# A change to a kernel

A Trainium2 kernel in raw Bass. Each change is traced through the code before it is run; then its result is given, and at the end why.

## The inputs

From the reference program:

~~~python
kernel_name = 'mk_hybrid_d1_jaxref_r4_7a97df'
~~~

The reference program's inputs, by name, type and shape:

~~~text
L0_attn_a_x: float32 [8, 512, 256]
L0_attn_a_c_attn_w: float32 [768, 256]
L0_attn_a_c_attn_b: float32 [768]
L0_attn_a_q2l_w: float32 [32, 16]
L0_attn_a_q2l_b: float32 [32]
L0_attn_a_kv2l_w: float32 [32, 16]
L0_attn_a_kv2l_b: float32 [32]
L0_attn_a_l2o_w: float32 [16, 32]
L0_attn_a_l2o_b: float32 [16]
L0_attn_a_wqk_w: float32 [32, 32]
L0_attn_a_wqk_b: float32 [32]
L0_attn_a_cproj_w: float32 [256, 256]
L0_attn_a_cproj_b: float32 [256]
L0_attn_b_gamma: float32 [256]
L0_attn_b_beta: float32 [256]
L0_attn_b_in_w: float32 [256, 1024]
L0_attn_b_conv_w: float32 [512, 4]
L0_attn_b_conv_b: float32 [512]
L0_attn_b_xproj_w: float32 [512, 96]
L0_attn_b_dt_w: float32 [64, 512]
L0_attn_b_dt_b: float32 [512]
L0_attn_b_A_log: float32 [512, 16]
L0_attn_b_D_skip: float32 [512]
L0_attn_b_conv_w_b: float32 [512, 4]
L0_attn_b_conv_b_b: float32 [512]
L0_attn_b_xproj_w_b: float32 [512, 96]
L0_attn_b_dt_w_b: float32 [64, 512]
L0_attn_b_dt_b_b: float32 [512]
L0_attn_b_A_log_b: float32 [512, 16]
L0_attn_b_D_skip_b: float32 [512]
L0_attn_b_merge_w: float32 [1024, 512]
L0_attn_b_out_w: float32 [512, 256]
L0_ffn_w_gate: float32 [704, 256]
L0_ffn_w_up: float32 [704, 256]
L0_ffn_w_down: float32 [256, 704]
~~~

## The kernel

This version passes the check below. Parts that the changes do not touch are left out, as marked.

~~~python
from contextlib import ExitStack
from itertools import chain
import numpy as np
import concourse.bass as bass
from concourse import mybir
from concourse.alu_op_type import AluOpType as ALU
ACT = mybir.ActivationFunctionType
AX = mybir.AxisListType
F32 = mybir.dt.float32
BF16 = mybir.dt.bfloat16
I32 = mybir.dt.int32
P = 128
B, T, C = 8, 512, 256
TT = T // P
CK = C // P
H, HD, L = 16, 16, 32
HPC = P // HD
HL = H * L
MT = HL // P
F = 704
FT = (F + P - 1) // P
FR = F - (FT - 1) * P
FH = F // 2
BLK = 16
# ... lines 25 to 31 stand in the diff
NU = NP * NQ
# ... lines 33 to 39 stand in the diff
NEG = -1e30
MAGIC = 1.5 * 2.0 ** 22
EXPONENT = 0x7F800000
LEAST, MOST = -1e-22, 1e25
TIE = 1.0 - 2.0 ** -22
EXP_SET = "natural_log_exp_and_others"
class Steps:
    def __init__(self, sem, known):
        self.sem, self.known = sem, known
        self.n = 0
        self.names = {}
    def mark(self, *name):
        self.n += 1
        if name:
            self.names[name] = self.n
        return 1
    def at(self, *name):
        return self.known.get(name, 1)
# ... lines 58 to 61 left out
    order, at, ready_t, ready_p = [], {}, {}, {}
# ... lines 63 to 87 left out
STEPS, HEAD_AT = attention_steps()
NS = len(STEPS)
LAST = [HEAD_AT[t, H - 1] for t in range(TT)]
RING = {i: n for n, i in enumerate(i for i in range(NS) if STEPS[i][0] == "S")}
# ... lines 92 to 96 left out
    return i
def earlier(i, n):
    return BY_RING.get(RING[i] - n, -1)
# ... lines 100 to 116 stand in the diff
    if b >= 1:
        stages += ["ffn2"]
    if b + 1 < B:
        stages += ["lat", "att", "ffn1", "early", "late"]
    out = [n for s in stages for n in VISITS[s]]
    assert len(out) <= 2 * NU, len(out)
    return out + [0] * (2 * NU - len(out))
# ... lines 124 to 129 left out
def hybrid_block(nc, known, d, out):
    with ExitStack() as ctx:
# ... lines 132 to 154 left out
        w_in = sb("w_in", [P, CK, 2 * DI])
        w_conv = sb("w_conv", [P, 2, DT, DC])
        b_conv = sb("b_conv", [P, 2, DT])
        w_x = sb("w_x", [P, 2, DT, XD])
        w_dt = sb("w_dt", [DR, 2, DI])
        b_dt = sb("b_dt", [P, 2, DT])
        neg_a = sb("neg_a", [P, 2, DT, DS])
        d_skip = sb("d_skip", [P, 2, DT])
        w_merge = sb("w_merge", [P, 2 * DT, DI])
# ... lines 164 to 180 left out
        def area(*shape, start=None, rows=P):
            if start is not None:
                place[0] = start
            n = int(np.prod(shape))
            a = place[0]
            place[0] += n
            assert place[0] <= ARENA, place[0]
            v = arena[0:rows, a:a + n]
            if len(shape) == 2:
                v = v.rearrange("p (a b) -> p a b", b=shape[1])
            if len(shape) == 3:
                v = v.rearrange("p (a b c) -> p a b c", b=shape[1], c=shape[2])
            return v
        ycat = area(2 * DT, T, start=0)
        soft = area(4, T)
        zt = soft[:, 3]
# ... lines 197 to 200 left out
        xT, xh, xq = area(CK, T), area(TT, C), area(TT, C)
        W = place[0]
        lat = [area(MT, T, start=W), area(MT, T)]
        val = area(TT * C + HD)
        at_cs = place[0]
        cs, sn = area(2, T), area(2, T)
        pr, prT = area(2, T, start=at_cs), area(3, T)
        yT, einv_wide = area(T, start=at_xT), area(T)
        qz = area(MT, 4, P)
        qnx = [area(2 * C, start=W), area(2 * C)]
        sg, hh, qn, qm = area(F), area(F), area(F), area(F)
# ... lines 212 to 222 stand in the diff
        rows_gu = area(2 * F * CK)
        rows_d = area(CK * F)
        qk17, bq17 = area(2, 2 * L, rows=17), area(3 * H, rows=17)
        kv2l_a, l2oT, mt17 = area(17, rows=L), area(HD, rows=L), area(HD, rows=17)
        lob = area(HD, rows=1)
        rep16, heads_of = area(P, rows=HD), area(HPC)
        bd, bdv = [area(HPC, 2 * L), area(HPC, 2 * L)], area(HPC, HD)
        a_log = area(2, DT * DS)
        psum = ctx.enter_context(nc.psum_tensor("banks", [P, 8, T], F32))
        rows_bc = scratch("rows_bc", (B, 2, 2 * DS, T))
        kept_x = scratch("kept_x", (B, P, TT, C))
        kept_zs = scratch("kept_zs", (B, P, DT, T))
        kept_xc = scratch("kept_xc", (B, 2, P, DT, T))
        kept_z = scratch("kept_z", (B, 2, P, DT, T))
        s_fold, s_mid, s_w = sem("fold_weights_loaded"), sem("front_weights_loaded"), sem("weights_loaded")
        s_xin, s_out = sem("x_loaded"), sem("out_stored")
        s_rows = [sem("b_c_rows_stored_0"), sem("b_c_rows_stored_1")]
        s_kept_x, s_kept_zs = sem("residual_stored"), sem("gate_stored")
        s_kept_xc = [sem("xc_stored_0"), sem("xc_stored_1")]
        s_kept_z = [sem("dt_input_stored_0"), sem("dt_input_stored_1")]
        s_x, s_yg = sem("residual_loaded"), sem("gate_loaded")
        s_zt = sem("dt_input_loaded")
# ... lines 245 to 247 left out
        V = Steps(sem("vector_steps"), known.get("V", {}))
        A = Steps(sem("scalar_steps"), known.get("A", {}))
        E = Steps(sem("tensor_steps"), known.get("E", {}))
        G = Steps(sem("gpsimd_steps"), known.get("G", {}))
# ... lines 252 to 306 left out
        def weight_rows(i):
            return rows_gu[:, i * F:i * F + F] if i < 2 * CK else rows_d[:, (i - 2 * CK) * F:(i - 2 * CK) * F + F]
# ... lines 309 to 313 left out
            return (3 + 4 * w + 2 * h + k) % 8
        def unit(K):
            b, k = divmod(K, NU)
# ... lines 317 to 325 stand in the diff
            return (SB[0], SB[1]) if j in (0, 2, 4, 5, 6) else (SB[2], SB[3])
        LAT_AT = (4, 6, 8, 10, 12, 15, 18, 20)
        def prep_bank(m):
            return SB[(2 + m) % 4]
        def dt_bank(m):
            return (SB[0], SB[1], SB[3], SB[2])[m]
# ... lines 332 to 336 left out
        def _(sp):
# ... lines 338 to 342 left out
                sp.dma_start(dst, src, allow_slow_non_contiguous=True).then_inc(s_mid, 16)
            for dst, src in loads:
                sp.dma_start(dst, src, allow_slow_non_contiguous=True).then_inc(s_w, 16)
# ... lines 346 to 355 stand in the diff
                            sp.wait_ge(s_kept_zs, done)
                            for s in range(2):
                                sp.wait_ge(s_kept_xc[s], done)
                                sp.wait_ge(s_kept_z[s], done)
# ... lines 360 to 362 left out
                            sp.dma_start(xin[:, :, :], x_dram[n]).then_inc(s_xin, 16)
                        if c is not None:
# ... lines 365 to 370 stand in the diff
            def latents(n):
                for v in range(LAT_N):
                    if v == 3 and n >= 2:
                        store_out(n - 2)
                    yield
            def prep(n):
                for v in range(PREP_N):
# ... lines 378 to 396 stand in the diff
                if c is not None:
                    yield from idle(FFN_N)
                if n is not None:
                    yield from latents(n)
                    yield from idle(ATT_N + FFN_N)
                    yield from prep(n)
# ... lines 403 to 410 stand in the diff
                b, p = divmod(g, NP)
                s, m = divmod(p, DT)
                if g >= 2:
                    sp.wait_ge(V.sem, V.at("ycat", g - 2))
# ... lines 415 to 424 left out
            def spread_c(K):
# ... lines 426 to 431 left out
                elif K >= CS:
                    sp.wait_ge(V.sem, V.at("hc", K - CS, 1))
# ... lines 434 to 440 stand in the diff
            for K in range(CS):
                spread_c(K)
            for K in range(BS, BS + 2):
                spread_b(K)
            load_z(1)
            for b in range(B):
                visits = pace(b)
                side = beside(b - 1 if b >= 1 else None, b + 1 if b + 1 < B else None)
                for k in range(NU):
                    K = b * NU + k
                    g, q = divmod(K, NQ)
                    advance(side, visits[2 * k])
                    if K + BS + 2 < NK:
                        spread_b(K + BS + 2)
                    if K + CS < NK:
                        spread_c(K + CS)
                    if q == 0 and g + 1 < NG:
# ... lines 458 to 463 stand in the diff
            sp.wait_ge(s_out, 16 * B)
        @block.vector
        def _(v):
# ... lines 467 to 470 left out
            def scales(amax_, s):
                after(V.n)
                v.tensor_scalar(s, amax_, 1.0 / 6.0, 1e-12, ALU.mult, ALU.max).then_inc(V.sem, V.mark())
# ... lines 474 to 484 left out
            def magic(qm_):
                after(V.n)
                v.tensor_scalar(qm_, qm_, 1.0, MAGIC, ALU.max, ALU.mult).then_inc(V.sem, V.mark())
            def add_magic(qn_, qm_):
                after(V.n)
                v.tensor_tensor(qn_, qn_, qm_, ALU.add).then_inc(V.sem, V.mark())
# ... lines 491 to 495 left out
            def moments(w):
                after(V.n)
                v.tensor_tensor(moment[:, w, 0], stats[:, w, :, 1], stats[:, w, :, 4], ALU.add).then_inc(V.sem, V.mark())
                v.tensor_tensor(moment[:, w, 1], stats[:, w, :, 1], stats[:, w, :, 4], ALU.subtract
                                ).then_inc(V.sem, V.mark())
                v.tensor_tensor(moment[:, w, 2], stats[:, w, :, 2], stats[:, w, :, 5], ALU.add).then_inc(V.sem, V.mark())
                after(V.n)
                v.tensor_scalar(less_mean[:, w], moment[:, w, 0], -0.5, None, ALU.mult).then_inc(V.sem, V.mark())
                v.scalar_tensor_tensor(moment[:, w, 3], moment[:, w, 1], 0.25, moment[:, w, 1], ALU.mult, ALU.mult
                                       ).then_inc(V.sem, V.mark())
            def variance(w, *name):
# ... lines 507 to 510 left out
                v.tensor_scalar(ve[:, w], var[:, w], EPS, None, ALU.add).then_inc(V.sem, V.mark("var", *name))
            def merge(c, n):
                for i in range(MERGE_N):
# ... lines 514 to 523 left out
                    if c is not None:
                        if i in (3, 6, 8, 11):
                            j = (3, 6, 8, 11).index(i)
                            v.wait_ge(E.sem, E.at("merged", c, j))
                            if j == 0:
                                v.wait_ge(s_yg, 16 * (c + 1))
                            v.tensor_tensor(yg[:, j], yg[:, j], psum[:, SB[j]], ALU.mult
                                            ).then_inc(V.sem, V.mark("yg", c, j))
                        if 13 <= i < 13 + TT:
                            t = i - 13
                            v.wait_ge(E.sem, E.at("mamba", c, t))
                            if t == 0:
                                v.wait_ge(s_x, 16 * (c + 1))
# ... lines 537 to 542 left out
            def ffn(b, f):
                for i in range(FFN_N):
# ... lines 545 to 561 left out
                    for t in range(TT):
                        d = i - tile_at(t)
                        if d == 5:
                            v.wait_ge(E.sem, E.at("up", b, f, t))
                            v.wait_ge(A.sem, A.at("silu", b, f, t))
                            v.tensor_tensor(hh.rearrange("p (a b) -> p a b", b=FH),
                                            sg.rearrange("p (a b) -> p a b", b=FH),
                                            psum[:, SB[2]:SB[3] + 1, 0:FH], ALU.mult).then_inc(V.sem, V.mark("h", b, f, t))
# ... lines 570 to 585 left out
                        if d == 18:
                            v.wait_ge(E.sem, E.at("down", b, f, t))
                            v.tensor_tensor(x[:, t], x[:, t], psum[:, SB[4], 0:C], ALU.add
                                            ).then_inc(V.sem, V.mark("ffn_out", b, f, t))
                        if d == 19 and f == 0:
                            v.wait_ge(V.sem, V.at("ffn_out", b, f, t))
                            tile_stats(1, x[:, t], t)
                    yield
            def latents(n):
                for i in range(LAT_N):
                    for j, first in enumerate(LAT_AT):
                        w, m = divmod(j, MT)
                        for r, (to, table) in enumerate(((cs, cos), (sn, sin))):
                            if i == first + 1 + r:
                                v.wait_ge(E.sem, E.at("lat_ps", n, j, r))
                                if j >= 2:
                                    v.wait_ge(G.sem, G.at("lat", n, j - 2))
# ... lines 603 to 607 left out
            def attention(n):
                for i in range(ATT_N):
                    if 0 <= i - 1 < NS:
# ... lines 611 to 618 left out
                        if kind == "T":
                            v.wait_ge(E.sem, E.at("einvT", n, t))
                            v.wait_ge(A.sem, A.at("yT", n, t))
                            v.tensor_tensor(yT, yT, psum[:, bank], ALU.mult).then_inc(V.sem, V.mark("divided", n, t))
                        if kind == "P":
                            v.wait_ge(E.sem, E.at("proj", n, t))
                            if t == 0 and n >= 2:
                                v.wait_ge(s_out, 16 * (n - 1))
# ... lines 627 to 638 left out
            def prep(n):
                for i in range(PREP_N):
# ... lines 641 to 643 left out
                    if i == 2:
                        v.wait_ge(G.sem, G.at("rstd", n, "prep"))
                        v.tensor_tensor(ve3[:, :], rstd[:, 1], rstd[:, 1], ALU.mult).then_inc(V.sem, V.mark())
                        after(V.n)
# ... lines 648 to 668 stand in the diff
                if c is not None:
                    yield from ffn(c, 1)
                if n is not None:
# ... lines 672 to 675 left out
            def make_ycat(g):
# ... lines 677 to 679 left out
                if p == 0 and b >= 1:
                    v.wait_ge(E.sem, E.at("merged", b - 1, DT - 1))
                v.scalar_tensor_tensor(ycat[:, p], xcr[:, g % 2], d_skip[:, s, m:m + 1], psum[:, YB],
                                       ALU.mult, ALU.add).then_inc(V.sem, V.mark("ycat", g))
# ... lines 684 to 693 left out
            v.tensor_scalar(qk17[:, :, L:2 * L:2], qk17[:, :, 1:L:2], -1.0, None, ALU.mult).then_inc(V.sem, V.mark())
# ... lines 695 to 708 left out
            v.tensor_tensor(bdv, psum[:, 2, 0:HD].unsqueeze(1).to_broadcast([P, HPC, HD]),
                            heads_of.unsqueeze(2).to_broadcast([P, HPC, HD]), ALU.mult).then_inc(V.sem, V.mark("bdv"))
# ... lines 711 to 732 left out
            for b in range(B):
                visits = pace(b)
                side = beside(b - 1 if b >= 1 else None, b + 1 if b + 1 < B else None)
                for k in range(NU):
# ... lines 737 to 739 left out
                    for e in range(2):
# ... lines 741 to 746 left out
                        v.tensor_tensor_scan(products if e == 1 and shared(K) else factors, factors, products, 0.0,
                                             ALU.mult, ALU.add).then_inc(V.sem, V.mark("scan", K, e))
# ... lines 749 to 761 left out
        def _(g):
# ... lines 763 to 769 left out
            def merge(c, n):
# ... lines 771 to 800 left out
                                                    ).then_inc(G.sem, G.mark("lat", n, j))
# ... lines 802 to 833 left out
                                                ).then_inc(G.sem, G.mark("residual", n))
# ... lines 835 to 846 left out
                nc.gpsimd.tensor_tensor(soft[:, 1], soft[:, 1], soft[:, 3], ALU.add).then_inc(G.sem, G.mark("soft_sum", p))
# ... lines 848 to 915 left out
        def _(a):
            def copy(dst, src, *name):
                nc.scalar.activation(dst, src, ACT.Copy).then_inc(A.sem, A.mark(*name))
            def normalize(w, src, dst, t, *name):
                nc.scalar.activation(dst[:, t], src[:, t], ACT.Identity, bias=shift[:, w, t:t + 1],
                                     scale=rstd[:, w, t:t + 1]).then_inc(A.sem, A.mark(*name))
            def ffn(b, f):
                for i in range(FFN_N):
# ... lines 924 to 932 left out
                    for t in range(TT):
                        d = i - tile_at(t)
                        if d == 2:
                            a.wait_ge(E.sem, E.at("gate", b, f, t))
                            a.wait_ge(V.sem, V.at("h", b, f, t - 1) if t >= 1 else V.at("grid", b, f, "x", 1))
                            nc.scalar.activation(sg.rearrange("p (a b) -> p a b", b=FH), psum[:, SB[0]:SB[1] + 1, 0:FH],
                                                 ACT.Silu).then_inc(A.sem, A.mark("silu", b, f, t))
# ... lines 940 to 950 left out
            def latents(n):
                for i in range(LAT_N):
# ... lines 953 to 959 left out
                    for first, m in ((15, 0), (15, 1), (18, 2), (18, 3)):
                        if i == first:
                            a.wait_ge(E.sem, E.at("qf_ps", n, m))
                            nc.scalar.activation(lat[0][:, m], psum[:, SB[2 + m % 2]], ACT.Identity, bias=b_qk[:, 0:1],
                                                 scale=SCALE).then_inc(A.sem, A.mark("qf", n, m))
# ... lines 965 to 969 left out
            def attention(n):
                for i in range(ATT_N):
# ... lines 972 to 992 left out
                    for t in range(TT):
                        if i == LAST[t] + 5:
# ... lines 995 to 997 left out
                            copy(einv_wide.rearrange("p (h o) -> p h o", o=L),
                                 einv[:, t * H:t * H + H].unsqueeze(2).to_broadcast([P, H, L]), "einv_wide", n, t)
                        if i == LAST[t] + 6:
                            a.wait_ge(E.sem, E.at("mix", n, LAST[t]))
                            if t >= 1:
                                a.wait_ge(E.sem, E.at("proj", n, t - 1))
                            copy(yT, psum[:, SB[4]], "yT", n, t)
# ... lines 1005 to 1013 stand in the diff
                        for t in range(TT):
                            normalize(1, x, xh, t, "normed2", n, t)
                    if i == 4:
                        a.wait_ge(G.sem, G.at("rstd3", n))
                        a.wait_ge(A.sem, A.at("normed2", n, TT - 1))
                        for t in range(TT):
                            nc.scalar.activation(xq[:, t], xh[:, t], ACT.Copy, scale=rstd3[:, t:t + 1]
                                                 ).then_inc(A.sem, A.mark("normed3", n, t))
                    if i in (6, 7):
                        k = i - 6
                        a.wait_ge(E.sem, E.at("hT_ps", n, k))
                        nc.scalar.activation(xT[:, k], psum[:, SB[k]], ACT.Identity, bias=beta[:, k:k + 1],
                                             scale=gamma[:, k:k + 1]).then_inc(A.sem, A.mark("hT", n, k))
# ... lines 1027 to 1062 stand in the diff
                if c is not None:
                    yield from ffn(c, 1)
                if n is not None:
# ... lines 1066 to 1070 left out
            nc.scalar.activation(b_qk[:, :], b_qk[:, :], ACT.Copy, scale=SCALE).then_inc(A.sem, A.mark())
# ... lines 1072 to 1092 left out
            for k in range(CK):
                for c in range(3):
                    n = min(T, 2 * F - c * T)
                    a.wait_ge(E.sem, E.at("w_gu", k, c))
                    copy(w_gu[:, k, c * T:c * T + n], psum[:, c, 0:n], "w_gu", k, c)
            for c in range(FT):
                M = P if c < FT - 1 else FR
                a.wait_ge(E.sem, E.at("w_down", c // 2))
                copy(w_down[0:M, c], psum[0:M, c // 2, (c % 2) * C:(c % 2) * C + C], "set_up")
            drain(front)
# ... lines 1103 to 1114 stand in the diff
                nc.scalar.activation(soft[:, 0], soft[:, 0], ACT.Exp, scale=-1.0).then_inc(A.sem, A.mark("soft_exp", p))
                a.wait_ge(A.sem, A.at("soft_exp", p))
                nc.scalar.activation(soft[:, 2], soft[:, 0], ACT.Identity, bias=1.0).then_inc(A.sem, A.mark("soft_one", p))
            def soft_ln(p):
                a.wait_ge(A.sem, A.at("soft_one", p))
                nc.scalar.activation(soft[:, 3], soft[:, 2], ACT.Ln).then_inc(A.sem, A.mark("soft_ln", p))
                a.wait_ge(A.sem, A.at("soft_ln", p))
                nc.scalar.activation(soft[:, 2], soft[:, 2], ACT.Identity, bias=minus_one[:, :]
                                     ).then_inc(A.sem, A.mark("soft_back", p))
            def factors(K, e):
# ... lines 1125 to 1131 left out
                nc.scalar.activation(psum[:, e], dt[:, (K // NQ) % 2], ACT.Exp,
                                     scale=neg_a[:, s, m, 2 * q + e:2 * q + e + 1]).then_inc(A.sem, A.mark("dA", K, e))
# ... lines 1134 to 1156 left out
            drain(beside(B - 1, None))
        @block.tensor
        def _(pe):
            def accumulate(dst, pairs, *name):
                for i, (lhs, rhs) in enumerate(pairs):
                    mm = pe.matmul(dst, lhs, rhs, start=(i == 0), stop=(i == len(pairs) - 1))
                if name:
                    mm.then_inc(E.sem, E.mark(*name))
            def turn(dst, src, *name):
                mm = pe.transpose(dst, src, ident[0:src.shape[0], 0:src.shape[0]])
                if name:
                    mm.then_inc(E.sem, E.mark(*name))
            summing = [False]
            def keep_busy():
# ... lines 1171 to 1186 stand in the diff
                                           start=(k == 0), stop=(k == 2 * DT - 1))
                            if k == 2 * DT - 1:
                                mm.then_inc(E.sem, E.mark("merged", c, j))
                        if 12 <= v < 12 + TT:
                            t = v - 12
                            if t == 0:
                                pe.wait_ge(V.sem, V.at("yg", c, DT - 1))
                            accumulate(psum[:, SB[t], 0:C],
                                       [(yg[:, k, t * P:t * P + P], w_out[:, k]) for k in range(DT)], "mamba", c, t)
                    yield
            def ffn(b, f):
                for i in range(FFN_N):
# ... lines 1199 to 1209 left out
                    for t in range(TT):
# ... lines 1211 to 1223 left out
                        if d in (12, 14):
                            half = (d - 12) // 2
                            if d == 12:
# ... lines 1227 to 1229 left out
                                else:
                                    pe.wait_ge(V.sem, V.at("ffn_out", b, f, t - 1))
# ... lines 1232 to 1243 left out
            def latents(n):
                for i in range(LAT_N):
# ... lines 1246 to 1251 left out
                    for j, first in enumerate(LAT_AT):
                        w, m = divmod(j, MT)
                        for r in range(2):
                            if i == first + r:
                                if j == 0 and r == 0:
                                    pe.wait_ge(A.sem, A.at("xT", n, CK - 1))
                                if j == 1 and r == 0 and n >= 2:
                                    pe.wait_ge(V.sem, V.at("ffn_out", n - 2, 1, TT - 1))
# ... lines 1260 to 1270 left out
                            pe.wait_ge(G.sem, G.at("lat", n, m))
# ... lines 1272 to 1285 left out
            def attention(n):
                for i in range(ATT_N):
# ... lines 1288 to 1297 left out
                    if 0 <= i - 5 < NS and STEPS[i - 5][0] == "S" and mixed_with(i - 5) == i - 5:
# ... lines 1299 to 1306 left out
                        for k in range(t + 1):
                            for head, slot, e in mine:
                                r, m = HEADS[head]
                                at, c = k * C + HD * (4 * m + r), e * (t + 1) + k
                                mm = pe.matmul(psum[L * r:L * r + L, SB[4], m * P:m * P + P], val[:, at:at + L],
                                               prT[:, slot, c * P:c * P + P], start=(k == 0), stop=(k == t))
                        mm.then_inc(E.sem, E.mark("mix", n, j))
                    if i < NS:
# ... lines 1315 to 1325 left out
                        if kind == "S":
                            kl = (t + 1) * P
                            if i == 0:
                                pe.wait_ge(G.sem, G.at("lat", n, 2 * MT - 1))
# ... lines 1330 to 1350 left out
            def prep(n):
                for i in range(PREP_N):
                    keep_busy()
                    if i in (5, 6):
                        k = i - 5
                        pe.wait_ge(A.sem, A.at("normed3", n, TT - 1))
# ... lines 1357 to 1381 stand in the diff
                if c is not None:
                    yield from ffn(c, 1)
# ... lines 1384 to 1388 left out
            def state_sum(K):
                g, q = divmod(K, NQ)
                if q == 0 and g >= 1:
                    pe.wait_ge(V.sem, V.at("ycat", g - 1))
# ... lines 1393 to 1395 left out
                for e in range(last + 1):
# ... lines 1397 to 1400 left out
                    mm = pe.matmul(psum[:, YB], ident[:, :], dBu[K % SLOTS][:, e],
                                   start=(q == 0 and e == 0), stop=(q == NQ - 1 and e == last))
                mm.then_inc(E.sem, E.mark("summed", K))
# ... lines 1404 to 1440 left out
            pe.wait_ge(G.sem, G.at("wq", 2 * CK - 1))
# ... lines 1442 to 1448 left out
            pe.wait_ge(G.sem, G.at("wq", 3 * CK - 1))
            for c in range(FT):
                M = P if c < FT - 1 else FR
                if c % 2 == 0:
                    pe.wait_ge(A.sem, A.at("w_gu", CK - 1, c // 2))
# ... lines 1454 to 1459 left out
            for b in range(B):
                visits = pace(b)
                side = beside(b - 1 if b >= 1 else None, b + 1 if b + 1 < B else None)
                for k in range(NU):
                    K = b * NU + k
                    if K >= 1:
# ... lines 1466 to 1471 stand in the diff
def constants():
    bf16 = mybir.dt.np(BF16)
# ... lines 1474 to 1507 left out
~~~

## The check

Each version is built for the chip and then run in the instruction-level simulator with its race detector on. The run must end, and the outputs must be finite and agree with the reference within bounds. A version can fail by a data race, a semaphore race, a deadlock, NaN or inf, wrong values, a read of memory that it has not written, or a refusal by the build. The simulator fills memory that was never written with NaN and refuses most reads of bytes that still belong to an earlier tile.

## Change 1, to the kernel above

~~~diff
--- before.py
+++ after.py
@@ -25,7 +25,6 @@
 DI, DS, DC, DR = 512, 16, 4, 64
 DT = DI // P
 PAD = DC - 1
-TP = T + 2 * PAD
 XD = DR + 2 * DS
 EPS = 1e-5
 NP, NQ = 2 * DT, DS // 2
@@ -33,7 +32,7 @@
 NK = B * NU
 NG = B * NP
 SLOTS, BS, CS = 4, 2, 3
-ADDED, SHARED = range(21, 43), ()
+ADDED, SHARED = range(21, 43), tuple(range(15, NU, 2))
 YB = 2
 SB = (3, 4, 5, 6, 7)
 SCALE = float(L) ** -0.5
@@ -100,17 +99,18 @@
 def mixed_with(i):
     kind, t, o, n = STEPS[i]
     return i if n > 1 or o % 2 else i + 1
-MERGE_N, FFN_N, LAT_N, ATT_N, PREP_N = 18, 53, 26, NS + 3, 32
-PREP_EARLY = 25
+MERGE_N, FFN_N, LAT_N, ATT_N, PREP_N = 18, 53, 26, NS + 3, 27
+PREP_EARLY = 20
+EARLY_MERGE = (26, 34, 42, 50, 58)
 VISITS = {
-    "merge": (1, 1, 0, 3, 2, 0, 2, 3, 3, 3),
-    "ffn2": (1, 1, 4, 6, 8, 6, 3, 0, 5, 4, 4, 3, 6, 2),
-    "lat": (4, 0, 0, 5, 0, 1, 1, 2, 1, 1, 5, 0, 2, 3, 0, 1),
-    "att": (0, 3, 2, 0, 2, 0, 2, 0, 4, 0, 3, 0, 2, 1, 0, 1, 2, 1, 1, 2, 2, 2,
-            0, 0, 5, 0, 4, 0, 3, 0, 1, 2, 1, 0, 4, 1, 2, 2, 0, 3, 4, 0, 0, 3),
-    "ffn1": (2, 10, 10, 1, 7, 8, 0, 7, 4, 2, 2),
-    "early": (4, 2, 0, 1, 0, 1, 3, 0, 5, 4, 0, 1, 3, 1),
-    "late": (0, 1, 0, 0, 0, 2, 0, 0, 1, 0, 2, 0, 0, 0, 0, 0, 0, 1, 0),
+    "merge": (1, 1, 1, 1, 0, 5, 0, 2, 2, 5),
+    "ffn2": (1, 1, 9, 1, 10, 8, 3, 5, 3, 4, 4, 4),
+    "lat": (4, 0, 1, 1, 0, 3, 1, 1, 0, 2, 0, 3, 2, 2, 0, 6),
+    "att": (0, 4, 1, 0, 2, 0, 3, 0, 5, 1, 1, 0, 2, 2, 0, 0, 2, 3, 1, 1, 1, 1,
+            3, 4, 2, 1, 1, 0, 2, 0, 1, 1, 1, 0, 3, 1, 3, 5, 0, 4, 0, 0, 0, 3),
+    "ffn1": (2, 5, 6, 8, 9, 8, 0, 7, 4, 1, 3),
+    "early": (4, 1, 2, 1, 2, 0, 5, 1, 1, 0, 3, 0, 0),
+    "late": (2, 0, 2, 0, 0, 0, 0, 1, 0, 0, 2, 0, 0, 0, 0),
 }
 def pace(b):
     stages = ["merge"]
@@ -212,11 +212,11 @@
         qmx = sg[:, 0:2 * C]
         hq = area(2, F)
         hqT = area(2, FT, P)
-        xs = area(DT, TP, start=W)
+        zraw = [area(DT, T, start=W)]
         xc = [area(DT, T), arena[:, at_xT + CK * T:W].rearrange("p (a b) -> p a b", b=T)]
         xds = [area(T, rows=XD), area(T, rows=XD)]
         zs = area(DT, T)
-        zraw = zs
+        zraw += [zs]
         yg = arena[:, W:W + DT * T].rearrange("p (a b) -> p a b", b=T)
         qn_w, qm_w = [area(F, start=0), area(F)], [area(F), area(F)]
         wat = area(3 * CK, C)
@@ -317,9 +317,9 @@
             p, q = divmod(k, NQ)
             return b, p, q, p // DT, p % DT
         def added(K):
-            return K % NU in ADDED
+            return K < NK - NU and K % NU in ADDED
         def shared(K):
-            return K % NU in SHARED
+            return K >= NK - NU and K % NU in SHARED
         def tile_at(t):
             return 9 + 8 * t
         def lat_banks(j):
@@ -346,10 +346,7 @@
             def merge(c, n):
                 latest = min((c + 2 if n is None else n) - 1, B - 1)
                 for v in range(MERGE_N):
-                    if v == 0:
-                        if c == B - 1:
-                            store_out(c - 1)
-                            sp.wait_ge(s_out, 16 * c)
+                    if v == 0 and c != B - 1:
                         if latest >= 0:
                             done = 16 * (latest + 1)
                             sp.wait_ge(s_kept_x, done)
@@ -365,6 +362,11 @@
                             sp.dma_start(yg, kept_zs[c]).then_inc(s_yg, 16)
                             sp.dma_start(x[:, :, :], kept_x[c]).then_inc(s_x, 16)
                     yield
+            def last_loads():
+                store_out(B - 2)
+                sp.wait_ge(s_out, 16 * (B - 1))
+                sp.dma_start(yg, kept_zs[B - 1]).then_inc(s_yg, 16)
+                sp.dma_start(x[:, :, :], kept_x[B - 1]).then_inc(s_x, 16)
             def store_out(c):
                 sp.wait_ge(V.sem, V.at("ffn_out", c, 1, TT - 1))
                 sp.dma_start(out_dram[c], x[:, :, :]).then_inc(s_out, 16)
@@ -378,19 +380,19 @@
                     if v == 6:
                         sp.wait_ge(G.sem, G.at("residual", n))
                         sp.dma_start(kept_x[n], x[:, :, :]).then_inc(s_kept_x, 16)
-                    if v == 17:
+                    if v == 20:
                         sp.wait_ge(A.sem, A.at("z", n, DT - 1))
                         sp.dma_start(kept_zs[n], zs).then_inc(s_kept_zs, 16)
-                    for s, first in ((0, 19), (1, 25)):
-                        if v == first:
+                    for s, at_xc, at_rows, at_z in ((0, 16, 18, 23), (1, 20, 23, 26)):
+                        if v == at_xc:
                             sp.wait_ge(A.sem, A.at("xc", n, s, DT - 1))
                             sp.dma_start(kept_xc[n, s], xc[s]).then_inc(s_kept_xc[s], 16)
-                        if v == first + 2:
+                        if v == at_rows:
                             sp.wait_ge(A.sem, A.at("xds", n, s))
                             sp.dma_start(rows_bc[n, s], xds[s][DR:XD]).then_inc(s_rows[s], 16)
-                        if v == first + 5:
+                        if v == at_z:
                             sp.wait_ge(A.sem, A.at("zraw", n, s, DT - 1))
-                            sp.dma_start(kept_z[n, s], zraw).then_inc(s_kept_z[s], 16)
+                            sp.dma_start(kept_z[n, s], zraw[s]).then_inc(s_kept_z[s], 16)
                     yield
             def beside(c, n):
                 yield from merge(c, n)
@@ -403,8 +405,7 @@
             def load_z(g):
                 b, p = divmod(g, NP)
                 s, m = divmod(p, DT)
-                if g >= 1:
-                    sp.wait_ge(G.sem, G.at("soft_sum", g - 1))
+                sp.wait_ge(G.sem, G.at("soft_sum", g - 1))
                 sp.wait_ge(s_kept_z[s], 16 * (b + 1))
                 sp.dma_start(zt, kept_z[b, s, :, m]).then_inc(s_zt, 16)
             def load_xc(g):
@@ -434,7 +435,6 @@
                 rows = rows_bc[b, s, DS + 2 * q:DS + 2 * q + 2]
                 sp.dma_start(rows_c[K % CS], rows.unsqueeze(0).to_broadcast([P, 2, T])).then_inc(s_c[K % CS], 16)
             drain(beside(None, 0))
-            load_z(0)
             load_xc(0)
             for K in range(BS):
                 spread_b(K)
@@ -458,6 +458,8 @@
                         load_xc(g + 1)
                     if q == NQ - 2 and g + 2 < NG:
                         load_z(g + 2)
+                    if K == NK - NU + EARLY_MERGE[0]:
+                        last_loads()
                     advance(side, visits[2 * k + 1])
             drain(beside(B - 1, None))
             store_out(B - 1)
@@ -648,21 +650,19 @@
                         v.tensor_tensor(ve3[:, :], ve3[:, :], var[:, 1], ALU.mult).then_inc(V.sem, V.mark())
                         after(V.n)
                         v.tensor_scalar(ve3[:, :], ve3[:, :], EPS, None, ALU.add).then_inc(V.sem, V.mark("var3", n))
-                    if i == 4:
-                        v.memset(xs[:, :, 0:PAD], 0.0).then_inc(V.sem, V.mark())
-                        v.memset(xs[:, :, PAD + T:TP], 0.0).then_inc(V.sem, V.mark("padded", n))
-                    for s, first in ((0, 11), (1, 17)):
-                        if first <= i < first + 6:
-                            half, k = divmod(i - first, DC - 1)
-                            k += 1
-                            o = k if s == 0 else 2 * PAD - k
-                            for m in (2 * half, 2 * half + 1):
-                                if k == 1:
-                                    v.wait_ge(A.sem, A.at("tap", n, s, m))
+                    for s, first in ((0, 10), (1, 14)):
+                        if first <= i < first + DT:
+                            m = i - first
+                            for k in range(PAD):
+                                if k == 0:
+                                    v.wait_ge(A.sem, A.at("tap", n, 1, m))
                                 else:
                                     v.wait_ge(V.sem, V.at("conv", n, s, m, k - 1))
-                                v.scalar_tensor_tensor(xc[s][:, m], xs[:, m, o:o + T], w_conv[:, s, m, k:k + 1], xc[s][:, m],
-                                                       ALU.mult, ALU.add).then_inc(V.sem, V.mark("conv", n, s, m, k))
+                                late, early = slice(PAD - k, T), slice(0, T - PAD + k)
+                                to, at = (late, early) if s == 0 else (early, late)
+                                v.scalar_tensor_tensor(xc[s][:, m, to], psum[:, prep_bank(m), at], w_conv[:, s, m, k:k + 1],
+                                                       xc[s][:, m, to], ALU.mult, ALU.add
+                                                       ).then_inc(V.sem, V.mark("conv", n, s, m, k))
                     yield
             def beside(c, n):
                 yield from merge(c, n)
@@ -1005,9 +1005,12 @@
                     yield
             def prep(n):
                 def tap(s, m):
-                    o = 0 if s == 0 else 2 * PAD
-                    nc.scalar.activation(xc[s][:, m], xs[:, m, o:o + T], ACT.Identity, bias=b_conv[:, s, m:m + 1],
-                                         scale=w_conv[:, s, m, 0:1]).then_inc(A.sem, A.mark("tap", n, s, m))
+                    nc.scalar.activation(xc[s][:, m], psum[:, prep_bank(m)], ACT.Identity, bias=b_conv[:, s, m:m + 1],
+                                         scale=w_conv[:, s, m, PAD:DC]).then_inc(A.sem, A.mark("tap", n, s, m))
+                def activate(s):
+                    for m in range(DT):
+                        a.wait_ge(V.sem, V.at("conv", n, s, m, PAD - 1))
+                        nc.scalar.activation(xc[s][:, m], xc[s][:, m], ACT.Silu).then_inc(A.sem, A.mark("xc", n, s, m))
                 for i in range(PREP_N):
                     if i == 2:
                         a.wait_ge(G.sem, G.at("shift", n, "prep"))
@@ -1027,36 +1030,31 @@
                     if 9 <= i < 9 + DT:
                         m = i - 9
                         a.wait_ge(E.sem, E.at("xs_ps", n, m))
-                        copy(xs[:, m, PAD:PAD + T], psum[:, prep_bank(m)], "xs", n, m)
-                        a.wait_ge(V.sem, V.at("padded", n))
-                        a.wait_ge(A.sem, A.at("xs", n, m))
                         tap(0, m)
-                    if i == 16:
+                        if m == 0:
+                            a.wait_ge(G.sem, G.at("residual", n))
+                        tap(1, m)
+                    if i == 15:
+                        activate(0)
+                        nc.scalar.preload_act_table_set(EXP_SET)
+                    if i == 19:
                         for j in range(DT):
                             a.wait_ge(E.sem, E.at("z_ps", n, j))
                             nc.scalar.activation(zs[:, j], psum[:, prep_bank(j)], ACT.Silu).then_inc(A.sem, A.mark("z", n, j))
+                        activate(1)
                         nc.scalar.preload_act_table_set(EXP_SET)
-                    for s, first in ((0, 18), (1, 24)):
-                        if i == first:
-                            for m in range(DT):
-                                a.wait_ge(V.sem, V.at("conv", n, s, m, DC - 1))
-                                nc.scalar.activation(xc[s][:, m], xc[s][:, m], ACT.Silu).then_inc(A.sem, A.mark("xc", n, s, m))
-                            nc.scalar.preload_act_table_set(EXP_SET)
-                        if i == first + 2:
+                    for s, at_xd, first in ((0, 17, 21), (1, 22, 24)):
+                        if i in (first, first + 1):
+                            if s == 0 and i == first and n >= 1:
+                                a.wait_ge(s_kept_z[0], 16 * n)
+                            if s == 1 and i == first:
+                                a.wait_ge(s_kept_zs, 16 * (n + 1))
+                            for m in (2 * (i - first), 2 * (i - first) + 1):
+                                a.wait_ge(E.sem, E.at("dt_ps", n, s, m))
+                                copy(zraw[s][:, m], psum[:, dt_bank(m)], "zraw", n, s, m)
+                        if i == at_xd:
                             a.wait_ge(E.sem, E.at("xd_ps", n, s))
-                            copy(xds[s], psum[0:XD, SB[2]], "xds", n, s)
-                        if i in (first + 4, first + 5):
-                            if s == 0 and i == first + 4:
-                                a.wait_ge(s_kept_zs, 16 * (n + 1))
-                            if s == 1 and i == first + 4:
-                                a.wait_ge(s_kept_z[0], 16 * (n + 1))
-                            for m in (2 * (i - first - 4), 2 * (i - first - 4) + 1):
-                                a.wait_ge(E.sem, E.at("dt_ps", n, s, m))
-                                copy(zraw[:, m], psum[:, dt_bank(m)], "zraw", n, s, m)
-                    if 13 <= i < 13 + DT:
-                        if i == 13:
-                            a.wait_ge(G.sem, G.at("residual", n))
-                        tap(1, i - 13)
+                            copy(xds[s], psum[0:XD, SB[4]], "xds", n, s)
                     yield
             def beside(c, n):
                 yield from idle(MERGE_N)
@@ -1103,12 +1101,15 @@
             def soft_in(p):
                 b, i = divmod(p, NP)
                 s, m = divmod(i, DT)
-                a.wait_ge(s_zt, 16 * (p + 1))
+                z_in = zt if p >= 1 else zraw[0][:, 0]
                 if p >= 1:
+                    a.wait_ge(s_zt, 16 * p)
                     a.wait_ge(G.sem, G.at("dt", p - 1))
-                nc.scalar.activation(soft[:, 0], zt, ACT.Abs, bias=b_dt[:, s, m:m + 1]
+                else:
+                    a.wait_ge(A.sem, A.at("zraw", 0, 0, 0))
+                nc.scalar.activation(soft[:, 0], z_in, ACT.Abs, bias=b_dt[:, s, m:m + 1]
                                      ).then_inc(A.sem, A.mark("soft_abs", p))
-                nc.scalar.activation(soft[:, 1], zt, ACT.Relu, bias=b_dt[:, s, m:m + 1]
+                nc.scalar.activation(soft[:, 1], z_in, ACT.Relu, bias=b_dt[:, s, m:m + 1]
                                      ).then_inc(A.sem, A.mark("soft_relu", p))
             def soft_exp(p):
                 a.wait_ge(A.sem, A.at("soft_abs", p))
@@ -1171,16 +1172,26 @@
                 if summing[0]:
                     pe.matmul(psum[:, YB], zerob[:, :], identb[:, :].unsqueeze(1).to_broadcast([P, T // P, P]),
                               start=False, stop=False)
+            def merge_tiles(c, first, end):
+                for k in range(first, end):
+                    pe.wait_ge(V.sem, V.at("ycat", c * NP + k))
+                    if k == 0:
+                        pe.wait_ge(V.sem, V.at("ffn_out", c - 1, 1, TT - 1))
+                    for j in range(DT):
+                        mm = pe.matmul(psum[:, SB[j]], w_merge[:, k, j * P:j * P + P], ycat[:, k],
+                                       start=(k == 0), stop=(k == NP - 1))
+                        if k == NP - 1:
+                            mm.then_inc(E.sem, E.mark("merged", c, j))
             def merge(c, n):
                 for v in range(MERGE_N):
+                    if c == B - 1 and v == 0:
+                        merge_tiles(c, NP - 1, NP)
                     if c is not None:
-                        for i in range(3 * v, min(3 * v + 3, 2 * DT * DT)):
+                        for i in range(3 * v, min(3 * v + 3, 2 * DT * DT)) if c != B - 1 else ():
                             j, k = divmod(i, 2 * DT)
                             if i == 0:
                                 pe.wait_ge(V.sem, V.at("ycat", c * NP + NP - 2))
-                                pe.wait_ge(A.sem, A.at("zraw", min(c + 1, B - 1), 1, DT - 1))
-                                if c == B - 1:
-                                    pe.wait_ge(V.sem, V.at("ffn_out", c - 1, 1, TT - 1))
+                                pe.wait_ge(A.sem, A.at("zraw", c + 1, 1, DT - 1))
                             if i == 2 * DT - 1:
                                 pe.wait_ge(V.sem, V.at("ycat", c * NP + NP - 1))
                             mm = pe.matmul(psum[:, SB[j]], w_merge[:, k, j * P:j * P + P], ycat[:, k],
@@ -1357,25 +1368,33 @@
                         for t in range(TT):
                             turn(psum[:, SB[k], t * P:t * P + P], xq[:, t, k * P:k * P + P],
                                  *(("hT_ps", n, k) if t == TT - 1 else ()))
-                    if 8 <= i < 8 + 2 * DT:
-                        m = (i - 8) % DT
-                        if i == 8:
+                    if 8 <= i < 8 + DT:
+                        m = i - 8
+                        if m == 0:
                             pe.wait_ge(A.sem, A.at("hT", n, CK - 1))
-                        if i >= 8 + DT:
-                            pe.wait_ge(A.sem, A.at("xs", n, m))
-                        at = (i - 8) * P
-                        accumulate(psum[:, prep_bank(m)], [(w_in[:, k, at:at + P], xT[:, k]) for k in range(CK)],
-                                   "xs_ps" if i < 8 + DT else "z_ps", n, m)
-                    for s, first in ((0, 19), (1, 25)):
-                        if i == first:
-                            pe.wait_ge(A.sem, A.at("xc", n, s, DT - 1))
-                            accumulate(psum[0:XD, SB[2]], [(w_x[:, s, k], xc[s][:, k]) for k in range(DT)], "xd_ps", n, s)
-                        if i in (first + 2, first + 3):
-                            if i == first + 2:
+                        accumulate(psum[:, prep_bank(m)],
+                                   [(w_in[:, k, m * P:m * P + P], xT[:, k]) for k in range(CK)], "xs_ps", n, m)
+                    if 15 <= i < 15 + DT:
+                        m = i - 15
+                        pe.wait_ge(V.sem, V.at("conv", n, 1, m, PAD - 1))
+                        accumulate(psum[:, prep_bank(m)],
+                                   [(w_in[:, k, DI + m * P:DI + m * P + P], xT[:, k]) for k in range(CK)], "z_ps", n, m)
+                    for s, at_xd, first in ((0, 16, 20), (1, 21, 23)):
+                        if i in (first, first + 1):
+                            if i == first:
                                 pe.wait_ge(A.sem, A.at("xds", n, s))
-                            for m in (2 * (i - first - 2), 2 * (i - first - 2) + 1):
+                            for m in (2 * (i - first), 2 * (i - first) + 1):
+                                if s == 0:
+                                    pe.wait_ge(A.sem, A.at("z", n, DT - 1))
+                                else:
+                                    pe.wait_ge(A.sem, A.at("zraw", n, 0, m))
                                 accumulate(psum[:, dt_bank(m)], [(w_dt[:, s, m * P:m * P + P], xds[s][0:DR])],
                                            "dt_ps", n, s, m)
+                        if i == at_xd:
+                            pe.wait_ge(A.sem, A.at("xc", n, s, DT - 1))
+                            if s == 1:
+                                pe.wait_ge(A.sem, A.at("xds", n, 0))
+                            accumulate(psum[0:XD, SB[4]], [(w_x[:, s, k], xc[s][:, k]) for k in range(DT)], "xd_ps", n, s)
                     yield
             def beside(c, n):
                 yield from merge(c, n)
@@ -1466,6 +1485,9 @@
                         state_sum(K - 1)
                     advance(side, visits[2 * k])
                     advance(side, visits[2 * k + 1])
+                    if b == B - 1 and k in EARLY_MERGE:
+                        i = EARLY_MERGE.index(k)
+                        merge_tiles(b, i + 2 if i else 0, i + 3)
             state_sum(NK - 1)
             drain(beside(B - 1, None))
         return {"V": V.table(), "A": A.table(), "E": E.table(), "G": G.table()}
~~~

### Trace

1. Hunks in order.
 - TP goes.
 - SHARED becomes odd units 15 to 63.
 - PREP_N is 27, PREP_EARLY 20; EARLY_MERGE and new VISITS arrive.
 - The arena loses xs; zraw becomes a pair, one at W, one on zs.
 - `added` holds outside the last batch, `shared` inside it.
 - Sync queue: the last merge's loads move to `last_loads`; store visits move; load_z(0) goes.
 - Vector: the convolution reads PSUM prep banks.
 - Scalar: both taps come from PSUM; Silu, xds and zraw visits move; `soft_in(0)` reads zraw[0].
 - Tensor: `merge_tiles`; z_ps, xd_ps and dt_ps move; xd_ps goes to SB[4].

2. Do the visit tables still exhaust each stage? merge: 1+1+1+1+5+2+2+5 = 18. ffn2: 53. lat: 26. att: 30+35 = 65, the same as the old table. ffn1: 53. early: 20. late: 7, and 20+7 = 27. Lengths 10+12+16+44+11+13+15 = 121, within the asserted 2*NU = 128. Nothing is left unvisited.

3. Convolution arithmetic, PAD = 3. The tap uses `w_conv[:, s, m, PAD:DC]`, index 3, on x[t], with the bias. For s=0, k=0 writes [3:512] from x[0:509], so out[t] gains w0*x[t-3]. For k=2 it is [2-1=1:512] from x[0:511]. For s=1 the slices swap: out[t] gains w[k]*x[t+3-k]. The old offsets o=k and o=6-k into the padded tile say the same, with zeros for the edges. Lengths match. Each scalar_tensor_tensor has one PSUM input (in0), with in1 and out in SBUF, all fp32, which is legal under the Trainium skill's PSUM page, which allows one tensor input from PSUM.

4. Can two engines meet in a prep bank? prep_bank gives m=0..3 banks 5, 6, 3, 4. Tensor xs_ps(m) runs at visits 8..11, after `A.at("hT", n, CK - 1)`, so the hT reads of banks 3 and 4 are over. Scalar tap(0,m) and tap(1,m) follow xs_ps(m). Vector conv(0,m,0) waits `A.at("tap", n, 1, m)`, the later of the two taps. While Vector is in bank 5, Scalar is in bank 6. Tensor's z_ps(m) then waits `V.at("conv", n, 1, m, PAD - 1)`, which counts past conv(0,m,2) too. No pair overlaps on one bank.

5. Same-engine reads after writes on Vector: k=1 waits conv(...,0) and k=2 waits conv(...,1). Silu in `activate` waits conv(...,2). Those names are marked with k 0..2, so the default of 1 in `at` does not hide a missing name here.

6. xc[1] lies over xh and xq, and tap(1) moved from visit 13 to 9. Who still reads xh and xq? xq is read by the hT_ps transposes; Scalar has already waited on both in visits 6 and 7, and those waited normed3, so Scalar's xh reads are done as well. The gpsimd residual is covered by `a.wait_ge(G.sem, G.at("residual", n))` before tap(1,0). Closed.

7. Remaining prep visits, hunting for a cycle:
 - xc0 Scalar 15, xd_ps0 Tensor 16, xds0 Scalar 17.
 - z_ps Tensor 15..18, z Scalar 19.
 - dt_ps0 Tensor 20..21 waits z(3) and xds0; zraw0 Scalar 21..22.
 - xd_ps1 Tensor 21 waits xc1 (Scalar 19) and xds0; xds1 Scalar 22.
 - dt_ps1 Tensor 23..24 waits zraw(0,m) on the same dt_bank(m).
 - zraw1 Scalar 24..25 waits s_kept_zs, stored at sync visit 20.

 Sync stores at 16, 18, 20, 23 and 26 each follow a smaller visit. Every edge points backwards, and SB[4] holds xd_ps1 only after xds0 has read xd_ps0.

8. zraw[0] at W: who overwrites it? yg is the same 2048 columns; lat[0] and qnx start there too. For c=None, n=1 the sync merge has latest=0 and waits s_kept_z[0] at 16 before loading xin, on which latents(1) depend. For c=6, n=None: latest = min(8-1, 7) = 7, so 128 is awaited before yg. zraw[1] over zs is held by `a.wait_ge(s_kept_zs, 16 * (n + 1))`.

9. `soft_in(0)` reads zraw[0][:,0] directly. It waits zraw(0,0,0) and stands after `drain(front)`. Could latents(1) overwrite it first? The gpsimd lat lines are partly left out, but soft_sum(0), which gpsimd needs for the first dt, consumes soft[:,1], written after the Abs read. No printed line puts a lat write earlier.

10. s_zt counts: load_z(1) is the first, giving 16; `soft_in(p)` waits 16*p. load_z(g) waits soft_sum(g-1), so soft[:,3] is never loaded while in use, and no two loads are in flight together. For p=1: 16; for p=63: 63 loads, 1008. Counts agree.

11. Last batch, b=7. beside(6, None) has 18+53 visits, used up in 22 half units, by unit 10. At unit 26 `merge_tiles(7, 0, 3)` waits ycat 56..58 and ffn_out(6,1,3). Is ycat 58 reachable? state_sum of local unit 24, issued at loop k=25, already waited for it. At k=34 tile 3, at 58 tile 6; tile 7 comes in the drain. That is eight tiles, start at k=0, stop at k=7, one group per bank 3..6.

12. Does anything write banks 3..6 between units 26 and 63? state_sum and keep_busy write bank 2, the dA writes go to banks 0 and 1, and ffn(6) is over by ffn_out. The zraw wait dropped for c=7 was already met by c=6, which waits zraw(7,1,3).

13. `last_loads` at unit 26: store_out(6), then s_out at 16*7; seven stores (0..6) have been issued. yg and x are loaded after it; mamba(6) and ffn(6) are finished readers. s_yg and s_x reach 128, which Vector's merge waits for. Merge v=0 is skipped for c=7, so no second load. The final wait is 128. In `last_loads` Sync blocks at unit 26 only on work paced before unit 11 and on its own stores, so no hang.

14. SHARED was empty, so its branches now run for the first time. The printed scan writes `products` in place for e=1 over the same indices as in1. The gpsimd part, the spread_c wait and `last` in state_sum are left out, so the printed lines neither convict nor clear them. added and shared are disjoint by batch.

15. Weighing: no printed line leaves an access unordered or a count short. The riskiest new access is Vector reading PSUM prep banks against Tensor's z_ps, closed by `pe.wait_ge(V.sem, V.at("conv", n, 1, m, PAD - 1))`. The remaining doubt is the newly live shared path. The forecast is a pass.

Verdict before the run: it passes the check (chance of passing: 82 in 100).

### Result

The version passed the check. It also gave the right result on a Trainium2 chip.

## Why change 1 passed

A near version failed with a data race:

~~~text
PsumBankConflict: PSUM bank conflict (core 0): DVE READ(banks) and the earlier Activation READ(banks) both use PSUM bank 5, partitions 0-31, and nothing orders them: the earlier instruction is Activation instruction #196 and engine DVE is only synchronized with Activation instructions through #195.
Prior Instruction I-16311 : ACT Activation wait:S[gpsimd_steps]>=37 out=[dt.float32@sb_arena_set+19456:[[29200, 128], [1, 512]]] in=[dt.float32@banks_set+2560:[[4096, 128], [1, 512]], dt.float32@sb_b_conv_set+4:[[8, 128], [1, 1]], dt.float32@sb_w_conv_set+19:[[32, 128], [1, 1]], 0] func=ActivationFunctionType.Identity  update:S[scalar_steps]++1
[cut]
~~~

From that version to this one (the hunks that bear on the fault; 9 others are left out):

~~~diff
--- before.py
+++ after.py
@@ -653,5 +656,5 @@
                             for k in range(PAD):
                                 if k == 0:
-                                    v.wait_ge(A.sem, A.at("tap", n, s, m))
+                                    v.wait_ge(A.sem, A.at("tap", n, 1, m))
                                 else:
                                     v.wait_ge(V.sem, V.at("conv", n, s, m, k - 1))
~~~

The place most likely to break is the first convolution read. Scalar reads each prep bank twice, `tap(0, m)` then `tap(1, m)`, and Vector reads the same bank next. `v.wait_ge(A.sem, A.at("tap", n, 1, m))` waits for the later tap; steps on `A.sem` count up in mark order, so it covers both.

The near version waited on `A.at("tap", n, s, m)`, which for s = 0 is only the first tap. Its message fits that wait: Activation #196 reads `banks_set+2560`, and 2560 / 512 is bank 5, `prep_bank(0)`. Its offsets `sb_b_conv_set+4` and `sb_w_conv_set+19` are s = 1, m = 0, index 3, and its gpsimd wait is the residual wait placed between the taps. It is therefore `tap(1, 0)`, while DVE was synchronized only through #195, `tap(0, 0)`. The DVE instruction is not printed in full; `conv(n, 0, 0, 0)` is likely.

The deciding rule is in the message and on the PSUM page: two engines on one bank and quadrant need an order, reads against reads included. The page measured wrong data for such pairs on trn2; no chip run of the near version is shown. On the other side, z_ps waits for the last convolution step of its bank.

The trace in hindsight. Step 4 decided it: it names the wait on `A.at("tap", n, 1, m)` as "the later of the two taps", exactly what the near version lacked.

One clause of step 4 is false: "While Vector is in bank 5, Scalar is in bank 6". Scalar may have gone on to banks 3 and 4, and by conv(1, 0) all eight taps are done, since conv(0, 3) waited for tap(1, 3). The conclusion stands. Step 3 also slips in writing the start for k = 2 as "2-1": it is `PAD - k` = 3 - 2, which gives the same 1.

Step 15 ranks Vector against z_ps highest; the near run broke at Vector against Scalar, which step 4 had closed. Steps 8, 9 and 14 rest partly on left-out lines (the xin visit, the gpsimd lat writes, the shared path). The pass settles those doubts for the simulator, and the chip result was right too.

To carry over. When a change makes a second engine read a PSUM bank directly, find every access the first engine makes to that bank and check that the wait names the last one, reads included.
